# A change to a kernel

A Trainium2 kernel in Tile for eight cores. Each change is traced through the code before it is run; then its result is given, and at the end why.

## The inputs

From the reference program:

~~~python
kernel_name = 'mk_flamingo_gated_d1_seqx_r4_573a83'
~~~

The reference program's inputs, by name, type and shape, before any split over the cores:

~~~text
x: bfloat16 [16, 128, 256]
ctx_1024: bfloat16 [16, 128, 256]
g_xattn: bfloat16 [1]
g_ffn: bfloat16 [1]
L0_xattn_Wq: bfloat16 [256, 256]
L0_xattn_bq: bfloat16 [256]
L0_xattn_Wk: bfloat16 [256, 256]
L0_xattn_bk: bfloat16 [256]
L0_xattn_Wv: bfloat16 [256, 256]
L0_xattn_bv: bfloat16 [256]
L0_xattn_Wo: bfloat16 [256, 256]
L0_xattn_bo: bfloat16 [256]
L0_ffn_Wg: bfloat16 [256, 16]
L0_ffn_W1: bfloat16 [16, 256, 512]
L0_ffn_b1: bfloat16 [16, 512]
L0_ffn_W11: bfloat16 [16, 256, 512]
L0_ffn_b11: bfloat16 [16, 512]
L0_ffn_W2: bfloat16 [16, 512, 256]
L0_ffn_b2: bfloat16 [16, 256]
L0_ffn_Ws1: bfloat16 [256, 1024]
L0_ffn_bs1: bfloat16 [1024]
L0_ffn_Ws11: bfloat16 [256, 1024]
L0_ffn_bs11: bfloat16 [1024]
L0_ffn_Ws2: bfloat16 [1024, 256]
L0_ffn_bs2: bfloat16 [256]
~~~

## The kernel

This version passes the check below.

~~~python
import numpy as np
import concourse.bass as bass
import concourse.tile as tile
from concourse import mybir
from concourse.libnrt import (
    TRN2_NUM_CORES_PER_NODE as NODE,
    PhysicalAddress,
    get_dma_mask_from_physical,
    logical_to_physical_core_id,
)
from concourse.kernels.custom_comms.operand import DstId, remote_transfer
F32 = mybir.dt.float32
BF = mybir.dt.bfloat16
U16 = mybir.dt.uint16
U32 = mybir.dt.uint32
I32 = mybir.dt.int32
ALU = mybir.AluOpType
ACT = mybir.ActivationFunctionType
AX = mybir.AxisListType
C = 64
CAP = 64
NE = 16
G4 = 4
def input_shard_spec():
    a = ("core_a", "core_b", "hbm")
    return {"x": (a, None, None), "ctx_1024": (a, None, None)}
def _bf16_bits(a):
    return (np.ascontiguousarray(a, dtype=np.float32).view(np.uint32) >> 16).astype(np.uint16)
def kernel(tc, ins, outs):
    nc = tc.nc
    with tc.sbuf_pool(name="w", bufs=1) as wp, tc.sbuf_pool(name="s", bufs=1) as sp, \
            tc.psum_pool(name="ps", bufs=1) as pp:
        rx = sp.tile([128, G4, 2, 4, C], BF, name="rx")
        yr = sp.tile([128, 8, 256], BF, name="yr")
        every = sp.tile([128, 2, 8, 256], BF, name="every")
        with tc.collective(replica_groups=[list(range(8))], shared_outs=[rx[:], yr[:], every[:]], sems=5) as cc:
            with tc.manual_schedule():
                _body(tc, nc, ins, outs, wp, sp, pp, cc, rx, yr, every)
def _body(tc, nc, ins, outs, wp, sp, pp, cc, rx, yr, every):
    V, A, P, T, SP = nc.vector, nc.scalar, nc.gpsimd, nc.tensor, nc.sync
    out = outs[0]
    p = np.arange(128)
    ident = np.eye(128)
    cb_np = np.concatenate([ident, (p[:, None] < p[None, :]), np.ones((128, 128)),
                            np.broadcast_to(np.arange(1, 129), (128, 128)), p[:, None]], 1)
    cf_np = np.concatenate([(p[:, None] // 16 == np.arange(8)[None, :]), np.broadcast_to(np.arange(16), (128, 16)),
                            np.broadcast_to(np.arange(1, 385), (128, 384)), ident], 1).astype(np.float32)
    NB = cb_np.shape[1]
    cb_d = nc.inline_tensor(_bf16_bits(cb_np), name="cb16")
    cf_d = nc.inline_tensor(np.ascontiguousarray(cf_np), name="cf32")
    def st(shape, dt, name, bufs=None):
        if bufs:
            return sp.tile(shape, dt, name=name, tag=name, bufs=bufs)
        return sp.tile(shape, dt, name=name)
    def gen(dt=F32, tag="g", bufs=6):
        return pp.tile([128, 512] if dt == F32 else [128, 1024], dt, name=tag, tag=tag, bufs=bufs)
    def on_arms(f):
        for arm in tc.SwitchCoreId([mybir.EngineType.Pool], n=2 * NODE):
            phys_of = [logical_to_physical_core_id(lg, arm.node_id_4 & 1, trn_type="TRN2") for lg in range(NODE)]
            base = arm.logical % NODE
            base -= base % 8
            f(arm.logical % 8, phys_of[base:base + 8])
    def pick(ps, pd, n, taken):
        free = get_dma_mask_from_physical(ps, pd) & ~taken
        mine = [e for e in range(16) if free >> e & 1][:n]
        assert len(mine) == n
        return sum(1 << e for e in mine)
    def xfer(pd, mask, sem, src, dst):
        pa = PhysicalAddress.from_phys(pd)
        return remote_transfer(dst_ids=[DstId(rid=pa.rid, pnc=pa.pnc)], dma_engine_mask=mask, remote_sem=sem.sem, src=src, dst=dst)
    x = st([128, 2, 256], BF, "x")
    cx = st([128, 2, 256], BF, "cx")
    wraw = [st([128, 2, 256], BF, f"wraw{i}") for i in range(4)]
    cbu = st([128, NB], U16, "cb")
    cidu = st([128, 128], U16, "cid")
    cf = st([128, 536], F32, "cf")
    cb, idb = cbu[:].bitcast(BF), cidu[:].bitcast(BF)
    browa = st([128, 128], BF, "browa")
    browb = st([128, 128], BF, "browb")
    vpad = st([128, 256], BF, "vpad")
    gx = st([128, 2], BF, "gx")
    wg = st([128, 2, 16], BF, "wg")
    b2p = st([128, 256], BF, "b2p")
    b1p = st([128, 2, 512], BF, "b1p")
    ws1 = wp.tile([128, 2, 1024], BF, name="ws1")
    ws11 = wp.tile([128, 2, 1024], BF, name="ws11")
    ws2 = wp.tile([128, 8, 256], BF, name="ws2")
    w1 = wp.tile([128, 4, 2, 512], BF, name="w1")
    w11 = wp.tile([128, 4, 2, 512], BF, name="w11")
    w2 = wp.tile([128, 4, 4, 256], BF, name="w2")
    wz = st([128, 512], BF, "wz")
    nhalf = st([128, 2], F32, "nhalf")
    G = st([128, 2, 128], BF, "G")
    msk = st([128, 2, 128], BF, "msk")
    va = st([128, 2, 16, 17], BF, "va")
    def wload(eng, i, n):
        eng.dma_start(out=wraw[i][:], in_=ins["L0_xattn_" + n][:, :].rearrange("(k p) d -> p k d", p=128))
    def rows(eng, dst, name):
        eng.dma_start(out=dst, in_=ins["L0_" + name][:].rearrange("(t p) -> t p", p=128))
    V.memset(nhalf[:], -0.5)
    V.memset(wz[:], 0.0)
    V.memset(browa[:], 0.0)
    SP.dma_start(out=x[:], in_=ins["x"][:, :, :].rearrange("b t d -> t b d"))
    A.dma_start(out=cidu[:], in_=cb_d[:, 0:128])
    A.dma_start(out=cx[:], in_=ins["ctx_1024"][:, :, :].rearrange("b t d -> t b d"))
    wload(SP, 0, "Wk")
    wload(SP, 1, "Wq")
    rows(A, browa[2:4, :], "xattn_bk")
    rows(A, browa[0:2, :], "xattn_bq")
    rows(A, browa[4:6, :], "xattn_bv")
    SP.dma_start(out=cf[:, 0:24], in_=cf_d[:, 0:24])
    wload(SP, 2, "Wv")
    for t_ in (browb, vpad, b2p, G, msk):
        V.memset(t_[:], 0.0)
    P.dma_start(out=gx[:, 0:1], in_=ins["g_xattn"][:].unsqueeze(0).to_broadcast([128, 1]))
    P.dma_start(out=gx[:, 1:2], in_=ins["g_ffn"][:].unsqueeze(0).to_broadcast([128, 1]))
    P.dma_start(out=vpad[0:1, :], in_=ins["L0_xattn_bo"][:].unsqueeze(0))
    V.memset(G[:, :, 16:17], 1.0)
    V.memset(va[:, :, :, 16:17], 1.0)
    V.memset(b1p[:], 0.0)
    wload(SP, 3, "Wo")
    SP.dma_start(out=cbu[:], in_=cb_d[:, :])
    SP.dma_start(out=cf[:, 24:536], in_=cf_d[:, 24:536])
    SP.dma_start(out=wg[:], in_=ins["L0_ffn_Wg"][:, :].rearrange("(k p) e -> p k e", p=128))
    rows(SP, browb[0:8, :], "ffn_bs1")
    rows(SP, browb[8:16, :], "ffn_bs11")
    SP.dma_start(out=ws1[:], in_=ins["L0_ffn_Ws1"][:, :].rearrange("(k p) h -> p k h", p=128))
    SP.dma_start(out=ws11[:], in_=ins["L0_ffn_Ws11"][:, :].rearrange("(k p) h -> p k h", p=128))
    pid = SP.partition_id()
    e0 = (pid % G4) * 4
    for i, n in enumerate(["b1", "b11"]):
        SP.dma_start(out=browb[16 + 16 * i:32 + 16 * i, :], in_=ins["L0_ffn_" + n][bass.ds(e0, 4), :].rearrange("e (t p) -> (e t) p", p=128))
    SP.dma_start(out=ws2[:], in_=ins["L0_ffn_Ws2"][:, :].rearrange("(t p) d -> p t d", p=128))
    SP.dma_start(out=w1[:], in_=ins["L0_ffn_W1"][bass.ds(e0, 4)].rearrange("e (k p) h -> p e k h", p=128))
    SP.dma_start(out=w11[:], in_=ins["L0_ffn_W11"][bass.ds(e0, 4)].rearrange("e (k p) h -> p e k h", p=128))
    SP.dma_start(out=w2[:], in_=ins["L0_ffn_W2"][bass.ds(e0, 4)].rearrange("e (t p) d -> p e t d", p=128))
    SP.dma_start(out=b1p[0:16, 0, :], in_=ins["L0_ffn_b1"][:, :])
    SP.dma_start(out=b1p[0:16, 1, :], in_=ins["L0_ffn_b11"][:, :])
    tri_, ones_, iotac, ecol = (cb[:, 128:256], cb[:, 256:384], cb[:, 384:512], cb[:, 512:513])
    hmf, iota16, iotaf, idf = cf[:, 0:8], cf[:, 8:24], cf[:, 24:408], cf[:, 408:536]
    dmy = st([128, 1], F32, "dmy")
    A.activation(dmy[:], nhalf[:, 0:1], ACT.Exp)
    wps = gen()
    for _ in range(5):
        T.matmul(wps[:], lhsT=wz[:, 0:128], rhs=wz[:], start=True, stop=True)
    xn = st([128, 2, 256], BF, "xn")
    mva, rsa = st([128, 2, 2], F32, "mva"), st([128, 2], F32, "rsa")
    s6s = [st([128, 6], F32, f"s6{b}") for b in range(2)]
    for b in range(2):
        V.bn_stats(s6s[b][:], x[:, b, :])
    for b in range(2):
        V.bn_aggr(mva[:, b], s6s[b][:])
    V.tensor_scalar(rsa[:], mva[:, :, 1], 1e-5, None, op0=ALU.add)
    P.tensor_tensor(rsa[:], rsa[:], nhalf[:], op=ALU.pow)
    P.dma_start(out=b2p[0:16, :], in_=ins["L0_ffn_b2"][:, :])
    P.dma_start(out=b2p[16:17, :], in_=ins["L0_ffn_bs2"][:].unsqueeze(0))
    def tr4(src, dst, evac):
        t = gen(BF)
        for k in range(2):
            for o in range(2):
                T.transpose(t[:, k * 256 + o * 128:k * 256 + o * 128 + 128], src[:, o, k * 128:k * 128 + 128], idb)
        evac(dst[:], t[:, 0:512].rearrange("p (k t) -> p k t", k=2))
    wT = [st([128, 2, 256], BF, f"wT{i}") for i in range(4)]
    cT = st([128, 2, 256], BF, "cT")
    xT = st([128, 2, 256], BF, "xT")
    kT = st([128, 2, 256], BF, "kT")
    kM = st([128, 2, 8, 256], BF, "kM")
    qT = st([128, 2, 256], BF, "qT")
    bca = st([128, 6], F32, "bca")
    bvc = st([128, 2], BF, "bvc")
    tr4(cx, cT, A.copy)
    tr4(wraw[0], wT[0], V.tensor_copy)
    tr4(wraw[1], wT[1], A.copy)
    t = gen(BF)
    T.transpose(t[:, 0:128], browa[:], idb)
    V.tensor_copy(bca[:, 0:4], t[:, 0:4])
    def proj(wi, rhs):
        ts = []
        for o in range(2):
            t = gen()
            for k in range(2):
                T.matmul(t[:, 0:256], lhsT=wT[wi][:, k, o * 128:o * 128 + 128], rhs=rhs[:, k, :], start=k == 0, stop=k == 1)
            ts.append(t)
        return ts
    tk = proj(0, cT)
    for b in range(2):
        V.tensor_scalar(xn[:, b, :], x[:, b, :], mva[:, b, 0:1], rsa[:, b:b + 1], op0=ALU.subtract, op1=ALU.mult)
    for o in range(2):
        A.activation(kT[:, o, :], tk[o][:, 0:256], ACT.Identity, bias=bca[:, 2 + o:3 + o])
    tr4(xn, xT, V.tensor_copy)
    tq = proj(1, xT)
    for o in range(2):
        A.activation(qT[:, o, :], tq[o][:, 0:256], ACT.Identity, bias=bca[:, o:o + 1])
    for h in range(8):
        V.tensor_scalar(kM[:, :, h, :], kT[:], hmf[:, h:h + 1], None, op0=ALU.mult)
    def vproj():
        tr4(wraw[2], wT[2], A.copy)
    def vproj2():
        t = gen()
        for b in range(2):
            for k in range(2):
                T.matmul(t[:, b * 256:b * 256 + 256], lhsT=cT[:, k, b * 128:b * 128 + 128], rhs=wT[2][:, k, :], start=k == 0, stop=k == 1)
        A.copy(va[:, :, :, 0:16], t[:].rearrange("p (b h d) -> p b h d", b=2, h=16))
    x1 = st([128, 2, 256], F32, "x1")
    tg = st([128, 2], F32, "tg")
    nms, pTs, aos = {}, {}, {}
    def s_max(i):
        b, g = divmod(i, 4)
        s_ps = gen()
        T.matmul(s_ps[:].rearrange("p (h t) -> p h t", h=4), lhsT=qT[:, g // 2, b * 128:b * 128 + 128],
                 rhs=kM[:, g // 2, 4 * (g % 2):4 * (g % 2) + 4, b * 128:b * 128 + 128], start=True, stop=True)
        nm = st([128, 4], BF, "nm", 4)
        V.tensor_reduce(nm[:], s_ps[:].rearrange("p (h t) -> p h t", h=4), axis=AX.X, op=ALU.max, negate=True)
        nms[i] = nm
    def s_exp(i):
        b, g = divmod(i, 4)
        stp = gen()
        for h in range(4):
            T.matmul(stp[:, h * 128:h * 128 + 128], lhsT=kM[:, g // 2, 4 * (g % 2) + h, b * 128:b * 128 + 128],
                     rhs=qT[:, g // 2, b * 128:b * 128 + 128], start=h == 0, stop=False, skip_group_check=True)
        for h in range(4):
            T.matmul(stp[:, h * 128:h * 128 + 128], lhsT=nms[i][:, h:h + 1].to_broadcast([128, 128]), rhs=idb, start=False, stop=h == 3, skip_group_check=True)
        pT = st([128, 4, 128], BF, "pT", 4)
        A.activation(pT[:], stp[:].rearrange("p (h t) -> p h t", h=4), ACT.Exp, scale=0.25)
        pTs[i] = pT
    def av(i):
        b, g = divmod(i, 4)
        if g == 0:
            aos[b] = gen(tag="ao", bufs=2)
        for h in range(4):
            hh = 4 * g + h
            T.matmul(aos[b][:, hh * 17:hh * 17 + 17], lhsT=pTs[i][:, h, :], rhs=va[:, b, hh, :], start=True, stop=True)
    ats, atT, ops = {}, {}, {}
    def norm(b):
        rec = st([128, 16], F32, "rec", 2)
        aov = aos[b][:, 0:272].rearrange("p (h d) -> p h d", d=17)
        V.reciprocal(rec[:], aov[:, :, 16])
        at = st([128, 16, 16], BF, "at", 2)
        V.tensor_tensor(at[:], aov[:, :, 0:16], rec[:].unsqueeze(2).to_broadcast([128, 16, 16]), op=ALU.mult)
        ats[b] = at
    def wo_bias(b):
        o_ps = gen()
        T.matmul(o_ps[:, 0:256], lhsT=ones_, rhs=vpad[:], start=True, stop=False)
        for k in range(2):
            T.matmul(o_ps[:, 0:256], lhsT=bvc[:, k:k + 1].to_broadcast([128, 128]), rhs=wT[3][:, k, :], start=False, stop=False)
        ops[b] = o_ps
    def norm_t(b):
        t = gen(BF)
        for k in range(2):
            T.transpose(t[:, k * 128:k * 128 + 128], ats[b][:, 8 * k:8 * k + 8, :].rearrange("p h d -> p (h d)"), idb)
        aT = st([128, 2, 128], BF, "aT", 2)
        A.copy(aT[:], t[:, 0:256].rearrange("p (k t) -> p k t", k=2))
        atT[b] = aT
    def wo(b):
        for k in range(2):
            T.matmul(ops[b][:, 0:256], lhsT=atT[b][:, k, :], rhs=wT[3][:, k, :], start=False, stop=k == 1)
        V.scalar_tensor_tensor(x1[:, b, :], ops[b][:, 0:256], tg[:, 0:1], x[:, b, :], op0=ALU.mult, op1=ALU.add)
    xf = st([128, 2, 256], F32, "xf")
    xb = st([128, 2, 256], BF, "xb")
    xfT = st([128, 2, 2, 128], F32, "xfT")
    xbT = st([128, 2, 2, 128], BF, "xbT")
    o0 = st([128, 2, 16], F32, "o0")
    pos1 = st([128, 2, 16], BF, "pos1")
    wgf = st([128, 2, 16], F32, "wgf")
    S = st([128, 2, 16, C], BF, "S")
    Sg = st([128, 2, 16, C], BF, "Sg")
    mvb, rsb = st([128, 2, 2], F32, "mvb"), st([128, 2], F32, "rsb")
    m8s, lgs, xts = {}, {}, {}
    def ln2_a(b):
        s6 = st([128, 6], F32, "s6b", 2)
        V.bn_stats(s6[:], x1[:, b, :])
        V.bn_aggr(mvb[:, b], s6[:])
        V.tensor_scalar(rsb[:, b:b + 1], mvb[:, b, 1:2], 1e-5, None, op0=ALU.add)
        P.tensor_tensor(rsb[:, b:b + 1], rsb[:, b:b + 1], nhalf[:, 0:1], op=ALU.pow)
    def ln2_b(b):
        V.tensor_scalar(xf[:, b, :], x1[:, b, :], mvb[:, b, 0:1], rsb[:, b:b + 1], op0=ALU.subtract, op1=ALU.mult)
        P.tensor_copy(xb[:, b, :], xf[:, b, :])
    def ln2_t(b):
        t = gen()
        for k in range(2):
            T.transpose(t[:, k * 128:k * 128 + 128], xf[:, b, k * 128:k * 128 + 128], idf)
        A.copy(xfT[:, b], t[:, 0:256].rearrange("p (k t) -> p k t", k=2))
        xts[b] = t
    def ln2_t2(b):
        A.copy(xbT[:, b], xts[b][:, 0:256].rearrange("p (k t) -> p k t", k=2))
    def logits(b):
        lg = gen()
        for k in range(2):
            T.matmul(lg[:, 0:16], lhsT=xfT[:, b, k, :], rhs=wgf[:, k, :], start=k == 0, stop=k == 1)
        lgs[b] = lg
    def topk(b):
        lg = lgs[b]
        m8, i8 = st([128, 8], F32, "m8", 2), st([128, 8], U32, "i8", 2)
        i8f = st([128, 2], F32, "i8f", 2)
        V.max(m8[:], lg[:, 0:16])
        V.max_index(i8[:], m8[:], lg[:, 0:16])
        V.tensor_copy(i8f[:], i8[:, 0:2])
        V.tensor_scalar(o0[:, b], iota16, i8f[:, 0:1], None, op0=ALU.is_equal)
        V.scalar_tensor_tensor(msk[:, b, 0:16], iota16, i8f[:, 1:2], o0[:, b], op0=ALU.is_equal, op1=ALU.add)
        m8s[b] = m8
    pps = {}
    def position(b):
        t = gen()
        if b == 0:
            T.matmul(t[:, 0:16], lhsT=tri_, rhs=msk[:, 0, 0:16], start=True, stop=True)
        else:
            T.matmul(t[:, 0:16], lhsT=ones_, rhs=msk[:, 0, 0:16], start=True, stop=False)
            T.matmul(t[:, 0:16], lhsT=tri_, rhs=msk[:, 1, 0:16], start=False, stop=True)
        pps[b] = t
    def position2(b):
        V.scalar_tensor_tensor(pos1[:, b, :], pps[b][:, 0:16], 1.0, msk[:, b, 0:16], op0=ALU.add, op1=ALU.mult)
    def build_S(b, lo, hi):
        n = hi - lo
        V.tensor_tensor(S[:, b, lo:hi], pos1[:, b, lo:hi].unsqueeze(2).to_broadcast([128, n, C]),
                        iotac[:, 0:C].unsqueeze(1).to_broadcast([128, n, C]), op=ALU.is_equal)
    gk = st([128, 2, 2], F32, "gk")
    def gates(b):
        d = st([128, 2], F32, "d", 2)
        V.tensor_scalar(d[:, 0:1], m8s[b][:, 0:1], m8s[b][:, 1:2], None, op0=ALU.subtract)
        A.activation(d[:, 1:2], d[:, 0:1], ACT.Tanh, scale=0.5)
        g1 = st([128, 16], F32, "g1", 2)
        V.tensor_scalar(gk[:, b, 0:1], d[:, 1:2], 0.5, 0.5, op0=ALU.mult, op1=ALU.add)
        V.tensor_scalar(gk[:, b, 1:2], d[:, 1:2], -0.5, 0.5, op0=ALU.mult, op1=ALU.add)
        V.tensor_tensor(g1[:], msk[:, b, 0:16], o0[:, b], op=ALU.subtract)
        V.tensor_scalar(g1[:], g1[:], gk[:, b, 1:2], None, op0=ALU.mult)
        V.scalar_tensor_tensor(G[:, b, 0:16], o0[:, b], gk[:, b, 0:1], g1[:], op0=ALU.mult, op1=ALU.add)
    def build_Sg(b):
        P.tensor_tensor(Sg[:, b], S[:, b], G[:, b, 0:16].unsqueeze(2).to_broadcast([128, 16, C]), op=ALU.mult)
    bcb = st([128, 48], F32, "bcb")
    hs = st([128, 2, 8, 128], BF, "hs")
    def ffn1(dst, W1, W11, rhs, n, b1, b11, eng=None):
        t = gen()
        for k in range(2):
            T.matmul(t[:, 0:n], lhsT=W1(k), rhs=rhs(k), start=k == 0, stop=k == 1)
        for k in range(2):
            T.matmul(t[:, n:2 * n], lhsT=W11(k), rhs=rhs(k), start=k == 0, stop=k == 1)
        s = st([128, 256], BF, "sil", 4)
        A.activation(s[:, 0:n], t[:, 0:n], ACT.Silu, bias=b1)
        (eng or V).scalar_tensor_tensor(dst, t[:, n:2 * n], b11, s[:, 0:n], op0=ALU.add, op1=ALU.mult)
    def shared1(b, h, eng=None):
        ffn1(hs[:, b, h, :], lambda k: ws1[:, k, h * 128:h * 128 + 128], lambda k: ws11[:, k, h * 128:h * 128 + 128],
             lambda k: xbT[:, b, k, :], 128, bcb[:, h:h + 1], bcb[:, 8 + h:9 + h], eng)
    for i in range(10):
        if i < 8:
            s_max(i)
        if i == 0:
            vproj()
        if i == 1:
            vproj2()
        if i == 6:
            norm_t(0)
        if 1 <= i <= 8:
            s_exp(i - 1)
        if i == 1:
            A.activation(tg[:], gx[:], ACT.Tanh)
        if i >= 2:
            av(i - 2)
        if i == 2:
            tr4(wraw[3], wT[3], A.copy)
            t = gen(BF)
            T.transpose(t[:, 0:128], browa[:], idb)
            V.tensor_copy(bvc[:], t[:, 4:6])
        if i == 3:
            wo_bias(0)
        if i == 5:
            norm(0)
        if i == 6:
            wo(0)
            ln2_a(0)
            P.tensor_copy(wgf[:], wg[:])
            wo_bias(1)
        if i == 7:
            ln2_b(0)
        if i == 8:
            ln2_t(0)
            ln2_t2(0)
            A.activation(dmy[:], nhalf[:, 0:1], ACT.Silu)
    norm(1)
    logits(0)
    topk(0)
    norm_t(1)
    wo(1)
    t = gen(BF)
    T.transpose(t[:, 0:128], browb[:], idb)
    A.copy(bcb[:], t[:, 0:48])
    position(0)
    ln2_a(1)
    position2(0)
    build_S(0, 0, 8)
    ln2_b(1)
    ln2_t(1)
    logits(1)
    gates(0)
    for h in range(2):
        shared1(0, h)
    topk(1)
    position(1)
    for h in range(2, 4):
        shared1(0, h)
    position2(1)
    build_S(0, 8, 16)
    build_S(1, 0, 8)
    build_S(1, 8, 16)
    ln2_t2(1)
    gT = st([128, G4, 2, 4, C], BF, "gT")
    for c in range(2):
        for m in range(2):
            t = gen()
            for b in range(2):
                T.matmul(t[:], lhsT=xb[:, b, m * 128:m * 128 + 128], rhs=S[:, b, 8 * c:8 * c + 8].rearrange("p e s -> p (e s)"), start=b == 0, stop=b == 1)
            (V.tensor_copy if m else A.copy)(gT[:, 2 * c:2 * c + 2, m], t[:].rearrange("p (d l s) -> p d l s", d=2, l=4))
    def dispatch(r, phys):
        first = r - r % 4
        taken, tr = 0, []
        for d in range(4):
            mask = pick(phys[r], phys[first + d], 4, taken)
            taken |= mask
            tr.append(xfer(phys[first + d], mask, cc.sems[0], gT[:, d].rearrange("p m l s -> p (m l s)"), rx[:, r % 4].rearrange("p m l s -> p (m l s)")))
        cc.remote_dma_fused(tr)
    on_arms(dispatch)
    cc.wait_inc(cc.sems[0], 16, acquire=[rx[:]])
    acc = [gen(tag="ao", bufs=2) for _ in range(2)]
    for h in range(4, 8):
        shared1(0, h)
    gates(1)
    for b in range(2):
        build_Sg(b)
    GT = st([128, 2, 128], BF, "GT")
    for h in range(8):
        shared1(1, h)
        if h == 3:
            t = gen(BF)
            for b in range(2):
                T.transpose(t[:, b * 128:b * 128 + 128], G[:, b, :], idb)
            V.tensor_copy(GT[:], t[:, 0:256].rearrange("p (b t) -> p b t", b=2))
    nb, bse = st([128, 4], F32, "nb"), st([128, 2], F32, "bse")
    nbb = st([128, 1], BF, "nbb")
    t = gen()
    for b in range(2):
        T.matmul(t[:, 0:1], lhsT=msk[:, b, :], rhs=ones_[:, 0:1], start=b == 0, stop=b == 1)
    V.tensor_scalar(nb[:, 0:1], t[:, 0:1], -float(CAP), 0.0, op0=ALU.add, op1=ALU.max)
    V.tensor_scalar(nb[:, 1:2], nb[:, 0:1], 1 / 32, 0.484375, op0=ALU.mult, op1=ALU.add)
    V.tensor_scalar(nb[:, 2:3], nb[:, 1:2], 8388608.0, -8388608.0, op0=ALU.add, op1=ALU.add)
    V.tensor_copy(nbb[:], nb[:, 2:3])
    t = gen()
    T.matmul(t[:, 0:16], lhsT=nbb[:].to_broadcast([128, 128]), rhs=tri_[:, 0:16], start=True, stop=True)
    T.matmul(t[:, 16:17], lhsT=tri_, rhs=nbb[:], start=True, stop=True)
    T.matmul(t[:, 17:18], lhsT=ones_, rhs=nbb[:], start=True, stop=True)
    ux, tot = st([128, 16], F32, "ux"), st([128, 1], I32, "tot")
    xs = st([128, 2, 16], F32, "xs")
    xo = st([128, 2, 16], F32, "xo")
    xk = st([128, 2, 3], F32, "xk")
    V.tensor_scalar(ux[:], t[:, 0:16], 32.0, -float(CAP), op0=ALU.mult, op1=ALU.add)
    V.tensor_scalar(bse[:, 0:1], t[:, 16:17], 32.0, None, op0=ALU.mult)
    V.tensor_copy(tot[:], t[:, 17:18])
    V.tensor_scalar(bse[:, 1:2], nb[:, 2:3], 32.0, bse[:, 0:1], op0=ALU.mult, op1=ALU.add)
    V.tensor_tensor(xs[:], pos1[:], ux[:].unsqueeze(1).to_broadcast([128, 2, 16]), op=ALU.add)
    V.scalar_tensor_tensor(xs[:], pos1[:], float(CAP), xs[:], op0=ALU.is_gt, op1=ALU.mult)
    V.tensor_tensor(xo[:], xs[:], o0[:], op=ALU.mult)
    V.tensor_reduce(xk[:, :, 2], xs[:], axis=AX.X, op=ALU.add)
    V.tensor_reduce(xk[:, :, 0], xo[:], axis=AX.X, op=ALU.add)
    V.tensor_tensor(xk[:, :, 1], xk[:, :, 2], xk[:, :, 0], op=ALU.subtract)
    xw1 = [wp.tile([128, 2, 512], BF, name=f"xw1{j}") for j in range(4)]
    xw11 = [wp.tile([128, 2, 512], BF, name=f"xw11{j}") for j in range(4)]
    xw2 = [wp.tile([128, 4, 256], BF, name=f"xw2{j}") for j in range(4)]
    E1 = st([128, 128], BF, "E1")
    ea, eb = st([128, 128], BF, "ea"), st([128, 128], BF, "eb")
    eid = st([128, 4], I32, "eid")
    Se, Sge = st([128, 2, 128], BF, "Se"), st([128, 2, 128], BF, "Sge")
    gTe, SgTe = st([128, 2, 128], BF, "gTe"), st([128, 2, 128], BF, "SgTe")
    he, sle = st([128, 4, 128], BF, "he"), st([128, 128], BF, "sle", 2)
    yTe, ye = st([128, 2, 128], BF, "yTe"), st([128, 256], BF, "ye")
    def x_plan(r):
        it = iotaf[:, 128 * r:128 * r + 128]
        V.tensor_scalar(ea[:], it, bse[:, 0:1], None, op0=ALU.is_gt)
        V.scalar_tensor_tensor(E1[:], it, bse[:, 1:2], ea[:], op0=ALU.is_le, op1=ALU.mult)
        t = gen()
        T.matmul(t[:, 0:128], lhsT=ecol.to_broadcast([128, 128]), rhs=E1[:], start=True, stop=True)
        V.tensor_copy(eid[:], t[:, 0:128].rearrange("p (j s) -> p j s", s=32)[:, :, 0])
        for j in range(4):
            e = SP.value_load(eid[0:1, j:j + 1], min_val=0, max_val=NE - 1)
            SP.dma_start(out=xw1[j][:], in_=ins["L0_ffn_W1"][bass.ds(e, 1)].rearrange("e (k p) h -> p (e k) h", p=128))
            SP.dma_start(out=xw11[j][:], in_=ins["L0_ffn_W11"][bass.ds(e, 1)].rearrange("e (k p) h -> p (e k) h", p=128))
            SP.dma_start(out=xw2[j][:], in_=ins["L0_ffn_W2"][bass.ds(e, 1)].rearrange("e (t p) d -> p (e t) d", p=128))
    def x_sel(r):
        it = iotaf[:, 128 * r:128 * r + 128]
        for b in range(2):
            V.tensor_scalar(eb[:], it, xk[:, b, 0:1], None, op0=ALU.is_equal)
            V.scalar_tensor_tensor(Se[:, b], it, xk[:, b, 1:2], eb[:], op0=ALU.is_equal, op1=ALU.add)
            V.tensor_scalar(ea[:], it, xk[:, b, 1:2], gk[:, b, 1:2], op0=ALU.is_equal, op1=ALU.mult)
            V.scalar_tensor_tensor(Sge[:, b], eb[:], gk[:, b, 0:1], ea[:], op0=ALU.mult, op1=ALU.add)
    def x_gather():
        t = gen()
        for m in range(2):
            for b in range(2):
                T.matmul(t[:, m * 128:m * 128 + 128], lhsT=xb[:, b, m * 128:m * 128 + 128], rhs=Se[:, b], start=b == 0, stop=b == 1)
        A.copy(gTe[:], t[:, 0:256].rearrange("p (m s) -> p m s", m=2))
        t = gen(BF)
        for b in range(2):
            T.transpose(t[:, b * 128:b * 128 + 128], Sge[:, b], idb)
        V.tensor_copy(SgTe[:], t[:, 0:256].rearrange("p (b s) -> p b s", b=2))
    def x_ffn1(j):
        t = gen()
        for i, W in enumerate((xw1, xw11)):
            o = 128 * i
            T.matmul(t[:, o:o + 128], lhsT=b1p[:, i, j * 128:j * 128 + 128], rhs=E1[:], start=i == 0, stop=False, skip_group_check=True)
            for q in range(4):
                for k in range(2):
                    T.matmul(t[:, o + 32 * q:o + 32 * q + 32], lhsT=W[q][:, k, j * 128:j * 128 + 128], rhs=gTe[:, k, 32 * q:32 * q + 32],
                             start=False, stop=i == 1 and q == 3 and k == 1, skip_group_check=True)
        sl = st([128, 128], BF, "sle", 2)
        A.activation(sl[:], t[:, 0:128], ACT.Silu)
        V.tensor_tensor(he[:, j, :], t[:, 128:256], sl[:], op=ALU.mult)
    def x_ffn2():
        t = gen()
        for q in range(4):
            for m in range(2):
                for j in range(4):
                    T.matmul(t[:, m * 128 + 32 * q:m * 128 + 32 * q + 32], lhsT=xw2[q][:, j, m * 128:m * 128 + 128], rhs=he[:, j, 32 * q:32 * q + 32],
                             start=j == 0, stop=j == 3)
        A.copy(yTe[:], t[:, 0:256].rearrange("p (m s) -> p m s", m=2))
    def x_ffn3():
        t = gen(BF)
        for m in range(2):
            T.transpose(t[:, m * 128:m * 128 + 128], yTe[:, m], idb)
        V.tensor_copy(ye[:], t[:, 0:256])
    x_plan(0)
    x_sel(0)
    for b in range(2):
        T.matmul(acc[b][:, 0:256], lhsT=GT[:, b], rhs=b2p[:], start=True, stop=False)
        for h in range(8):
            T.matmul(acc[b][:, 0:256], lhsT=hs[:, b, h, :], rhs=ws2[:, h, :], start=False, stop=False)
    SgT = st([128, 8, 256], BF, "SgT")
    def sgt(q):
        t = gen(BF)
        for j in range(4):
            for b in range(2):
                T.transpose(t[:, j * 256 + b * 128:j * 256 + b * 128 + 128], Sg[:, b].rearrange("p e s -> p (e s)")[:, (4 * q + j) * 128:(4 * q + j) * 128 + 128], idb)
        A.copy(SgT[:, 4 * q:4 * q + 4], t[:].rearrange("p (j t) -> p j t", j=4))
    ys = [st([128, 2, 2, 256], BF, f"y{c}") for c in range(2)]
    def ret(half):
        def f(r, phys):
            first = r - r % 4
            taken, tr = 0, []
            for s in range(4):
                for par in range(2):
                    mask = pick(phys[r], phys[first + s], 2, taken)
                    taken |= mask
                    tr.append(xfer(phys[first + s], mask, cc.sems[1 + half], ys[s // 2][64 * (s % 2):64 * (s % 2) + 64, half, par, :],
                                   yr[64 * par:64 * par + 64, (r % 4) * 2 + half, :]))
            cc.remote_dma_fused(tr)
        on_arms(f)
    hx = {}
    def ex1(l, j):
        if j == 0:
            hx[l] = st([128, 4, 256], BF, "h", 3)
        ffn1(hx[l][:, j, :], lambda k: w1[:, l, k, j * 128:j * 128 + 128], lambda k: w11[:, l, k, j * 128:j * 128 + 128],
             lambda k: rx[:, :, k, l, :], 256, bcb[:, 16 + l * 4 + j:17 + l * 4 + j], bcb[:, 32 + l * 4 + j:33 + l * 4 + j])
    def ex2(l):
        yp = gen()
        for c in range(2):
            for j in range(4):
                T.matmul(yp[:, c * 256:c * 256 + 256], lhsT=hx[l][:, j, c * 128:c * 128 + 128], rhs=w2[:, l, j, :], start=j == 0, stop=j == 3)
        V.tensor_copy(ys[0][:, l // 2, l % 2, :], yp[:, 0:256])
        A.copy(ys[1][:, l // 2, l % 2, :], yp[:, 256:512])
    for l in range(4):
        ex1(l, 0)
        ex1(l, 1)
        if l > 0:
            ex2(l - 1)
            if l == 2:
                ret(0)
        ex1(l, 2)
        ex1(l, 3)
        if l == 0:
            x_gather()
        if l >= 2:
            sgt(l - 2)
    x_ffn1(0)
    x_ffn1(1)
    ex2(3)
    ret(1)
    for half in range(2):
        cc.wait_inc(cc.sems[1 + half], 16, acquire=[yr[:]])
    x_ffn1(2)
    x_ffn1(3)
    for b in range(2):
        for q in (0, 2, 4, 6):
            T.matmul(acc[b][:, 0:256], lhsT=SgT[:, q, b * 128:b * 128 + 128], rhs=yr[:, q, :], start=False, stop=False)
    x_ffn2()
    x_ffn3()
    mine = st([128, 2, 256], BF, "mine")
    def send(b):
        def f(r, phys):
            n = 16 if r < 4 else 8
            cc.remote_dma_fused([xfer(phys[0], pick(phys[r], phys[0], n, 0), cc.sems[3 + b], mine[:, b, :], every[:, b, r, :])])
            if r == 0:
                cc.wait_inc(cc.sems[3 + b], 4 * 16 + 4 * 8, acquire=[every[:, b]])
        on_arms(f)
    for b in range(2):
        T.matmul(acc[b][:, 0:256], lhsT=SgTe[:, b], rhs=ye[:], start=False, stop=False)
        for q in (1, 3, 5, 7):
            T.matmul(acc[b][:, 0:256], lhsT=SgT[:, q, b * 128:b * 128 + 128], rhs=yr[:, q, :], start=False, stop=q == 7)
        V.scalar_tensor_tensor(mine[:, b, :], acc[b][:, 0:256], tg[:, 1:2], x1[:, b, :], op0=ALU.mult, op1=ALU.add)
        send(b)
    for b in range(2):
        SP.dma_start(out=out[:, :, :].rearrange("(r b) t d -> b t r d", b=2)[b], in_=every[:, b], cond=pid == 0)
~~~

## The check

Each version is built for the chip and then run in the instruction-level simulator with its race detector on. The run must end, and the outputs must be finite and agree with the reference within bounds. A version can fail by a data race, a semaphore race, a deadlock, NaN or inf, wrong values, a read of memory that it has not written, or a refusal by the build. The simulator fills memory that was never written with NaN and refuses most reads of bytes that still belong to an earlier tile. Tile gives a tile its slot at its first write; tiles of one tag take their slots in the order in which the code first writes them, while other ready work may be reordered; a deadlock over slots is found when the kernel is built.

## Change 1, to the kernel above

~~~diff
--- before.py
+++ after.py
@@ -97,7 +97,9 @@
         eng.dma_start(out=wraw[i][:], in_=ins["L0_xattn_" + n][:, :].rearrange("(k p) d -> p k d", p=128))
     def rows(eng, dst, name):
         eng.dma_start(out=dst, in_=ins["L0_" + name][:].rearrange("(t p) -> t p", p=128))
+    dmy = st([128, 1], F32, "dmy")
     V.memset(nhalf[:], -0.5)
+    A.activation(dmy[:], nhalf[:, 0:1], ACT.Exp)
     V.memset(wz[:], 0.0)
     V.memset(browa[:], 0.0)
     SP.dma_start(out=x[:], in_=ins["x"][:, :, :].rearrange("b t d -> t b d"))
@@ -138,11 +140,11 @@
     SP.dma_start(out=b1p[0:16, 1, :], in_=ins["L0_ffn_b11"][:, :])
     tri_, ones_, iotac, ecol = (cb[:, 128:256], cb[:, 256:384], cb[:, 384:512], cb[:, 512:513])
     hmf, iota16, iotaf, idf = cf[:, 0:8], cf[:, 8:24], cf[:, 24:408], cf[:, 408:536]
-    dmy = st([128, 1], F32, "dmy")
-    A.activation(dmy[:], nhalf[:, 0:1], ACT.Exp)
     wps = gen()
-    for _ in range(5):
-        T.matmul(wps[:], lhsT=wz[:, 0:128], rhs=wz[:], start=True, stop=True)
+    def warm(n):
+        for _ in range(n):
+            T.matmul(wps[:], lhsT=wz[:, 0:128], rhs=wz[:], start=True, stop=True)
+    warm(6)
     xn = st([128, 2, 256], BF, "xn")
     mva, rsa = st([128, 2, 2], F32, "mva"), st([128, 2], F32, "rsa")
     s6s = [st([128, 6], F32, f"s6{b}") for b in range(2)]
@@ -168,12 +170,6 @@
     qT = st([128, 2, 256], BF, "qT")
     bca = st([128, 6], F32, "bca")
     bvc = st([128, 2], BF, "bvc")
-    tr4(cx, cT, A.copy)
-    tr4(wraw[0], wT[0], V.tensor_copy)
-    tr4(wraw[1], wT[1], A.copy)
-    t = gen(BF)
-    T.transpose(t[:, 0:128], browa[:], idb)
-    V.tensor_copy(bca[:, 0:4], t[:, 0:4])
     def proj(wi, rhs):
         ts = []
         for o in range(2):
@@ -182,17 +178,28 @@
                 T.matmul(t[:, 0:256], lhsT=wT[wi][:, k, o * 128:o * 128 + 128], rhs=rhs[:, k, :], start=k == 0, stop=k == 1)
             ts.append(t)
         return ts
+    tr4(wraw[0], wT[0], V.tensor_copy)
+    tr4(cx, cT, A.copy)
+    tr4(wraw[1], wT[1], A.copy)
+    warm(1)
+    t = gen(BF)
+    T.transpose(t[:, 0:128], browa[:], idb)
+    for b in range(2):
+        V.tensor_scalar(xn[:, b, :], x[:, b, :], mva[:, b, 0:1], rsa[:, b:b + 1], op0=ALU.subtract, op1=ALU.mult)
+    V.tensor_copy(bca[:], t[:, 0:6])
     tk = proj(0, cT)
-    for b in range(2):
-        V.tensor_scalar(xn[:, b, :], x[:, b, :], mva[:, b, 0:1], rsa[:, b:b + 1], op0=ALU.subtract, op1=ALU.mult)
+    tr4(xn, xT, V.tensor_copy)
+    V.tensor_copy(bvc[:], bca[:, 4:6])
     for o in range(2):
         A.activation(kT[:, o, :], tk[o][:, 0:256], ACT.Identity, bias=bca[:, 2 + o:3 + o])
-    tr4(xn, xT, V.tensor_copy)
+    warm(1)
     tq = proj(1, xT)
     for o in range(2):
         A.activation(qT[:, o, :], tq[o][:, 0:256], ACT.Identity, bias=bca[:, o:o + 1])
-    for h in range(8):
-        V.tensor_scalar(kM[:, :, h, :], kT[:], hmf[:, h:h + 1], None, op0=ALU.mult)
+    def kmask(o, lo, hi):
+        for h in range(lo, hi):
+            V.tensor_scalar(kM[:, o, h, :], kT[:, o], hmf[:, h:h + 1], None, op0=ALU.mult)
+    kmask(0, 0, 8)
     def vproj():
         tr4(wraw[2], wT[2], A.copy)
     def vproj2():
@@ -343,6 +350,8 @@
     for i in range(10):
         if i < 8:
             s_max(i)
+        if i < 2:
+            kmask(1, 4 * i, 4 * i + 4)
         if i == 0:
             vproj()
         if i == 1:
@@ -357,17 +366,18 @@
             av(i - 2)
         if i == 2:
             tr4(wraw[3], wT[3], A.copy)
-            t = gen(BF)
-            T.transpose(t[:, 0:128], browa[:], idb)
-            V.tensor_copy(bvc[:], t[:, 4:6])
         if i == 3:
             wo_bias(0)
+            P.tensor_copy(wgf[:], wg[:])
+        if i == 4:
+            t = gen(BF)
+            T.transpose(t[:, 0:128], browb[:], idb)
+            A.copy(bcb[:], t[:, 0:48])
         if i == 5:
             norm(0)
         if i == 6:
             wo(0)
             ln2_a(0)
-            P.tensor_copy(wgf[:], wg[:])
             wo_bias(1)
         if i == 7:
             ln2_b(0)
@@ -379,26 +389,26 @@
     logits(0)
     topk(0)
     norm_t(1)
+    position(0)
     wo(1)
-    t = gen(BF)
-    T.transpose(t[:, 0:128], browb[:], idb)
-    A.copy(bcb[:], t[:, 0:48])
-    position(0)
     ln2_a(1)
     position2(0)
     build_S(0, 0, 8)
+    for h in range(3):
+        shared1(0, h, P)
     ln2_b(1)
     ln2_t(1)
+    build_S(0, 8, 16)
+    gates(0)
     logits(1)
-    gates(0)
-    for h in range(2):
-        shared1(0, h)
+    for h in range(3, 5):
+        shared1(0, h, P)
     topk(1)
     position(1)
-    for h in range(2, 4):
-        shared1(0, h)
+    cnt = gen()
+    for b in range(2):
+        T.matmul(cnt[:, 0:1], lhsT=msk[:, b, :], rhs=ones_[:, 0:1], start=b == 0, stop=b == 1)
     position2(1)
-    build_S(0, 8, 16)
     build_S(1, 0, 8)
     build_S(1, 8, 16)
     ln2_t2(1)
@@ -420,46 +430,36 @@
     on_arms(dispatch)
     cc.wait_inc(cc.sems[0], 16, acquire=[rx[:]])
     acc = [gen(tag="ao", bufs=2) for _ in range(2)]
-    for h in range(4, 8):
-        shared1(0, h)
-    gates(1)
-    for b in range(2):
-        build_Sg(b)
-    GT = st([128, 2, 128], BF, "GT")
-    for h in range(8):
-        shared1(1, h)
-        if h == 3:
-            t = gen(BF)
-            for b in range(2):
-                T.transpose(t[:, b * 128:b * 128 + 128], G[:, b, :], idb)
-            V.tensor_copy(GT[:], t[:, 0:256].rearrange("p (b t) -> p b t", b=2))
+    for h in range(5, 8):
+        shared1(0, h, P)
+    def shared2(b):
+        for h in range(8):
+            T.matmul(acc[b][:, 0:256], lhsT=hs[:, b, h, :], rhs=ws2[:, h, :], start=h == 0, stop=False)
+    shared1(1, 0)
     nb, bse = st([128, 4], F32, "nb"), st([128, 2], F32, "bse")
     nbb = st([128, 1], BF, "nbb")
-    t = gen()
-    for b in range(2):
-        T.matmul(t[:, 0:1], lhsT=msk[:, b, :], rhs=ones_[:, 0:1], start=b == 0, stop=b == 1)
-    V.tensor_scalar(nb[:, 0:1], t[:, 0:1], -float(CAP), 0.0, op0=ALU.add, op1=ALU.max)
+    ux, tot = st([128, 16], F32, "ux"), st([128, 1], I32, "tot")
+    xs = st([128, 2, 16], F32, "xs")
+    xo = st([128, 2, 16], F32, "xo")
+    xk = st([128, 2, 3], F32, "xk")
+    V.tensor_scalar(nb[:, 0:1], cnt[:, 0:1], -float(CAP), 0.0, op0=ALU.add, op1=ALU.max)
+    shared1(1, 1)
     V.tensor_scalar(nb[:, 1:2], nb[:, 0:1], 1 / 32, 0.484375, op0=ALU.mult, op1=ALU.add)
+    shared1(1, 2)
     V.tensor_scalar(nb[:, 2:3], nb[:, 1:2], 8388608.0, -8388608.0, op0=ALU.add, op1=ALU.add)
+    shared1(1, 3)
     V.tensor_copy(nbb[:], nb[:, 2:3])
+    shared2(0)
     t = gen()
     T.matmul(t[:, 0:16], lhsT=nbb[:].to_broadcast([128, 128]), rhs=tri_[:, 0:16], start=True, stop=True)
     T.matmul(t[:, 16:17], lhsT=tri_, rhs=nbb[:], start=True, stop=True)
     T.matmul(t[:, 17:18], lhsT=ones_, rhs=nbb[:], start=True, stop=True)
-    ux, tot = st([128, 16], F32, "ux"), st([128, 1], I32, "tot")
-    xs = st([128, 2, 16], F32, "xs")
-    xo = st([128, 2, 16], F32, "xo")
-    xk = st([128, 2, 3], F32, "xk")
+    shared1(1, 4)
+    V.tensor_scalar(bse[:, 0:1], t[:, 16:17], 32.0, None, op0=ALU.mult)
     V.tensor_scalar(ux[:], t[:, 0:16], 32.0, -float(CAP), op0=ALU.mult, op1=ALU.add)
-    V.tensor_scalar(bse[:, 0:1], t[:, 16:17], 32.0, None, op0=ALU.mult)
     V.tensor_copy(tot[:], t[:, 17:18])
+    shared1(1, 5)
     V.tensor_scalar(bse[:, 1:2], nb[:, 2:3], 32.0, bse[:, 0:1], op0=ALU.mult, op1=ALU.add)
-    V.tensor_tensor(xs[:], pos1[:], ux[:].unsqueeze(1).to_broadcast([128, 2, 16]), op=ALU.add)
-    V.scalar_tensor_tensor(xs[:], pos1[:], float(CAP), xs[:], op0=ALU.is_gt, op1=ALU.mult)
-    V.tensor_tensor(xo[:], xs[:], o0[:], op=ALU.mult)
-    V.tensor_reduce(xk[:, :, 2], xs[:], axis=AX.X, op=ALU.add)
-    V.tensor_reduce(xk[:, :, 0], xo[:], axis=AX.X, op=ALU.add)
-    V.tensor_tensor(xk[:, :, 1], xk[:, :, 2], xk[:, :, 0], op=ALU.subtract)
     xw1 = [wp.tile([128, 2, 512], BF, name=f"xw1{j}") for j in range(4)]
     xw11 = [wp.tile([128, 2, 512], BF, name=f"xw11{j}") for j in range(4)]
     xw2 = [wp.tile([128, 4, 256], BF, name=f"xw2{j}") for j in range(4)]
@@ -470,18 +470,27 @@
     gTe, SgTe = st([128, 2, 128], BF, "gTe"), st([128, 2, 128], BF, "SgTe")
     he, sle = st([128, 4, 128], BF, "he"), st([128, 128], BF, "sle", 2)
     yTe, ye = st([128, 2, 128], BF, "yTe"), st([128, 256], BF, "ye")
-    def x_plan(r):
-        it = iotaf[:, 128 * r:128 * r + 128]
-        V.tensor_scalar(ea[:], it, bse[:, 0:1], None, op0=ALU.is_gt)
-        V.scalar_tensor_tensor(E1[:], it, bse[:, 1:2], ea[:], op0=ALU.is_le, op1=ALU.mult)
-        t = gen()
-        T.matmul(t[:, 0:128], lhsT=ecol.to_broadcast([128, 128]), rhs=E1[:], start=True, stop=True)
-        V.tensor_copy(eid[:], t[:, 0:128].rearrange("p (j s) -> p j s", s=32)[:, :, 0])
+    eps = {}
+    def x_plan_a(r):
+        V.tensor_scalar(ea[:], iotaf[:, 128 * r:128 * r + 128], bse[:, 0:1], None, op0=ALU.is_gt)
+    def x_plan_b(r):
+        V.scalar_tensor_tensor(E1[:], iotaf[:, 128 * r:128 * r + 128], bse[:, 1:2], ea[:], op0=ALU.is_le, op1=ALU.mult)
+        eps[r] = gen()
+        T.matmul(eps[r][:, 0:128], lhsT=ecol.to_broadcast([128, 128]), rhs=E1[:], start=True, stop=True)
+    def x_plan_c(r):
+        V.tensor_copy(eid[:], eps[r][:, 0:128].rearrange("p (j s) -> p j s", s=32)[:, :, 0])
         for j in range(4):
             e = SP.value_load(eid[0:1, j:j + 1], min_val=0, max_val=NE - 1)
             SP.dma_start(out=xw1[j][:], in_=ins["L0_ffn_W1"][bass.ds(e, 1)].rearrange("e (k p) h -> p (e k) h", p=128))
             SP.dma_start(out=xw11[j][:], in_=ins["L0_ffn_W11"][bass.ds(e, 1)].rearrange("e (k p) h -> p (e k) h", p=128))
             SP.dma_start(out=xw2[j][:], in_=ins["L0_ffn_W2"][bass.ds(e, 1)].rearrange("e (t p) d -> p (e t) d", p=128))
+    def x_slots():
+        V.tensor_tensor(xs[:], pos1[:], ux[:].unsqueeze(1).to_broadcast([128, 2, 16]), op=ALU.add)
+        V.scalar_tensor_tensor(xs[:], pos1[:], float(CAP), xs[:], op0=ALU.is_gt, op1=ALU.mult)
+        V.tensor_tensor(xo[:], xs[:], o0[:], op=ALU.mult)
+        V.tensor_reduce(xk[:, :, 2], xs[:], axis=AX.X, op=ALU.add)
+        V.tensor_reduce(xk[:, :, 0], xo[:], axis=AX.X, op=ALU.add)
+        V.tensor_tensor(xk[:, :, 1], xk[:, :, 2], xk[:, :, 0], op=ALU.subtract)
     def x_sel(r):
         it = iotaf[:, 128 * r:128 * r + 128]
         for b in range(2):
@@ -524,12 +533,24 @@
         for m in range(2):
             T.transpose(t[:, m * 128:m * 128 + 128], yTe[:, m], idb)
         V.tensor_copy(ye[:], t[:, 0:256])
-    x_plan(0)
-    x_sel(0)
-    for b in range(2):
-        T.matmul(acc[b][:, 0:256], lhsT=GT[:, b], rhs=b2p[:], start=True, stop=False)
-        for h in range(8):
-            T.matmul(acc[b][:, 0:256], lhsT=hs[:, b, h, :], rhs=ws2[:, h, :], start=False, stop=False)
+    shared1(1, 6)
+    x_plan_a(0)
+    shared1(1, 7)
+    x_plan_b(0)
+    shared2(1)
+    x_plan_c(0)
+    gates(1)
+    for b in range(2):
+        build_Sg(b)
+    GT = st([128, 2, 128], BF, "GT")
+    def gate_bias():
+        t = gen(BF)
+        for b in range(2):
+            T.transpose(t[:, b * 128:b * 128 + 128], G[:, b, :], idb)
+        V.tensor_copy(GT[:], t[:, 0:256].rearrange("p (b t) -> p b t", b=2))
+    def gate_bias2():
+        for b in range(2):
+            T.matmul(acc[b][:, 0:256], lhsT=GT[:, b], rhs=b2p[:], start=False, stop=False)
     SgT = st([128, 8, 256], BF, "SgT")
     def sgt(q):
         t = gen(BF)
@@ -573,9 +594,16 @@
         ex1(l, 2)
         ex1(l, 3)
         if l == 0:
+            gate_bias()
+            x_slots()
+        if l == 1:
+            gate_bias2()
+            x_sel(0)
+        if l == 2:
+            sgt(0)
             x_gather()
-        if l >= 2:
-            sgt(l - 2)
+        if l == 3:
+            sgt(1)
     x_ffn1(0)
     x_ffn1(1)
     ex2(3)
@@ -584,10 +612,10 @@
         cc.wait_inc(cc.sems[1 + half], 16, acquire=[yr[:]])
     x_ffn1(2)
     x_ffn1(3)
+    x_ffn2()
     for b in range(2):
         for q in (0, 2, 4, 6):
             T.matmul(acc[b][:, 0:256], lhsT=SgT[:, q, b * 128:b * 128 + 128], rhs=yr[:, q, :], start=False, stop=False)
-    x_ffn2()
     x_ffn3()
     mine = st([128, 2, 256], BF, "mine")
     def send(b):
~~~

### Trace

1. Hunks in order.
- `dmy` and its Exp move up, right after the `nhalf` memset.
- The five dummy matmuls into `wps` become `warm(n)`: six at once, then one more at two later places. PSUM tag "g", 6 slots.
- `tr4(wraw[0])` goes before `tr4(cx)`. The `browa` transpose now copies six columns to `bca`, and `bvc` is cast from `bca[:, 4:6]`; `xn` is computed earlier.
- The `kM` masking is split by `o`: `kmask(0, 0, 8)`, then `kmask(1, ...)` at i = 0 and 1.
- `wgf` moves to i = 3; `bcb` moves to i = 4; the old `bvc` transpose goes.
- `position(0)` moves before `wo(1)`. `shared1(0, h)` for h = 0..7 gains the argument `P` and is regrouped as 3, 2 and 3.
- `cnt` is a new "g" tile, written after `position(1)` and read much later.
- `shared2(b)` opens the `acc[b]` groups; `gate_bias2` adds the GT term with `start=False`.
- `x_plan` splits into a, b and c; `x_slots` and `x_sel` move into the l loop, and `x_gather`, already in it, moves from l = 0 to l = 2; `x_ffn2` moves before the even-q accumulation.

2. Early Exp. `V.memset(nhalf[:], -0.5)` stands before `A.activation(dmy[:], nhalf[:, 0:1], ACT.Exp)`, so the source is written, and `dmy` is declared on the line above the memset. Closed.

3. Does holding `wps` over later "g" tiles lock the slots? Order of first writes: `wps` 1, `tr4(wraw[0])` 2, `tr4(cx)` 3, `tr4(wraw[1])` 4, `browa` 5, `tk[0]` 6, `tk[1]` 7. The last `warm(1)` stands after `tk[1]` and after `tr4(xn, xT)`, tile 8. Strict rotation would make `tk[1]` wait on a slot whose last user stands behind it on TensorE. The passing code settles whether slots rotate: `wo_bias(0)` at i = 3 opens `ops[0]`, used until `wo(0)` at i = 6. Between them come two tiles at i = 4, two at i = 5, and `norm_t`'s, `s_max`'s and `s_exp`'s at i = 6: seven. Rotation over six would have locked there, so a free slot is taken instead. Tile 2 is freed by the copy into `wT[0]`, which depends on nothing later, so `tk[1]` can have it; tile 8 can take tile 3's. No lock.

4. `wps` contents: each matmul has `start=True, stop=True` and nothing reads it. `wz` is zeroed before the first. Harmless.

5. `bca` and `bvc`. `V.tensor_copy(bca[:], t[:, 0:6])` takes six transposed rows of `browa`: 0:2 bq, 2:4 bk, 4:6 bv, all loaded by `rows`. `bca` is [128, 6], so the shape fits. `bvc` is first read by `wo_bias(0)`. bf16 to fp32 and back loses nothing. Fine.

6. `xn` before the copy: `mva` and `rsa` are written above by `bn_aggr` and the Pool `pow`. Fine.

7. `kmask`. `s_max(i)` reads `kM[:, g // 2, ...]`. For i = 0..3, g // 2 is 0 or 1: i = 0 and 1 give 0, i = 2 and 3 give 1. `kmask(1, 0, 4)` is issued at i = 0 and `kmask(1, 4, 8)` at i = 1, both before `s_max(2)`, which wants heads 0..3 of o = 1, and `s_max(3)`, which wants 4..7. Shapes: `kM[:, o, h, :]` and `kT[:, o]` are both [128, 256]. Closed by the order of the loop body.

8. `bcb` at i = 4 comes from `browb`, whose rows are queued on SP much earlier; its first reader is `shared1(0, 0, P)` after the loop. `wgf` at i = 3 precedes `logits(0)`. Both are written before they are read.

9. What does `shared1(0, h, P)` build? For h = 0: `ffn1(hs[:, b, h, :], ..., 128, bcb[:, h:h + 1], bcb[:, 8 + h:9 + h], eng)` with eng = `P`, which is `nc.gpsimd`. Inside `ffn1`, `t = gen()`, and `gen` returns `pp.tile(...)`, where `pp` is `tc.psum_pool`. Four matmuls fill `t[:, 0:128]` and `t[:, 128:256]`. ScalarE then writes `s` from `t[:, 0:n]`. The last line is `(eng or V).scalar_tensor_tensor(dst, t[:, n:2 * n], b11, s[:, 0:n], op0=ALU.add, op1=ALU.mult)`.

With eng = `P` this is a GpSimd instruction whose first tensor input is `t[:, 128:256]`, a PSUM operand.

10. Does anything copy that half to SBUF first? No line between the matmuls and the product does so, and the diff does not touch `ffn1`. Did the earlier version use this argument? There every call was `shared1(0, h)` or `shared1(1, h)`, so `eng` was None and VectorE ran; the passing kernel never exercised the parameter. Its other Pool compute instructions (`rsa`, `rsb`, `xb`, `wgf`, `Sg`) have SBUF operands only. The Trainium skill's PSUM page states that GpSimd has no PSUM read or write port, and that a GpSimd op with a PSUM operand fails the compiler back end's verifier. Eight instructions, h = 0..7, break this, with no dependence on data or schedule.

11. `cnt`: written after `position(1)`, read by `V.tensor_scalar(nb[:, 0:1], cnt[:, 0:1], ...)` after `shared1(1, 0)`. It stays live over the four gT tiles and four `ffn1` tiles, holding one of six slots, and by step 3 the others circulate. `msk` is complete after `topk(1)`. No fault here.

12. `acc`. `shared2(b)` has `start=h == 0`, so the first matmul clears the bank's bits; GT, yr and SgTe follow with `start=False`, and q = 7 has `stop`. `acc[0]` and `acc[1]` are separate full-bank tiles. `gate_bias2` at l = 1 comes after `gate_bias` at l = 0 writes `GT`, and `b2p` is loaded early. Same sum, reordered.

13. Overflow path. `x_plan_a` reads `bse[:, 0:1]`, and `x_plan_b` reads `bse[:, 1:2]`, written after `shared1(1, 5)`. `x_slots` at l = 0 makes `xk`, `x_sel` reads it at l = 1, and `gk` for b = 1 comes from `gates(1)` before the loop. `x_gather` at l = 2 follows `x_sel`. `x_ffn1` needs `E1` and `gTe`, both ready. `sgt(0)` and `sgt(1)` precede the accumulation that reads `SgT`. In order.

14. Weighing. The data order, slots and accumulation groups hold up. The one fault is the Pool `scalar_tensor_tensor` reading PSUM. It is met while the instruction is built or verified, before any simulated cycle, so it comes ahead of any run-time symptom. The forecast is a refusal by the build because an engine without a PSUM port is given a PSUM operand.

Verdict before the run: the build refuses it (chance of passing: 3 in 100).

### Result

The version was refused by the build.

~~~text
ValueError: I-542: Engine Pool is invalid for TensorScalarPtr instruction. Must be DVE. A scalar_tensor_tensor runs only on the Vector engine (DVE), and the compiler refuses the program. Use nc.vector.scalar_tensor_tensor
~~~

## Trying a fix

Steps 9 and 10 named the instruction: `shared1(0, h, P)` hands Pool the `scalar_tensor_tensor` in `ffn1`. I-542 rejects that opcode on Pool, ahead of the PSUM rule. A repair must satisfy both: ScalarE moves the biased half to SBUF and Pool only multiplies, which keeps the offload.

~~~diff
--- before.py
+++ after.py
@@ -344,5 +344,10 @@
         s = st([128, 256], BF, "sil", 4)
         A.activation(s[:, 0:n], t[:, 0:n], ACT.Silu, bias=b1)
-        (eng or V).scalar_tensor_tensor(dst, t[:, n:2 * n], b11, s[:, 0:n], op0=ALU.add, op1=ALU.mult)
+        if eng is None:
+            V.scalar_tensor_tensor(dst, t[:, n:2 * n], b11, s[:, 0:n], op0=ALU.add, op1=ALU.mult)
+        else:
+            u = st([128, 256], BF, "lin", 4)
+            A.activation(u[:, 0:n], t[:, n:2 * n], ACT.Identity, bias=b11)
+            eng.tensor_tensor(dst, u[:, 0:n], s[:, 0:n], op=ALU.mult)
     def shared1(b, h, eng=None):
         ffn1(hs[:, b, h, :], lambda k: ws1[:, k, h * 128:h * 128 + 128], lambda k: ws11[:, k, h * 128:h * 128 + 128],
~~~

Pool now gets only a bf16 `tensor_tensor` on SBUF operands, the form `build_Sg` already uses, while ScalarE reads PSUM. The four `lin` slots take 2 KiB per partition. New risks are one more bf16 rounding in eight hidden blocks of batch 0, and a fault elsewhere in the large reordering that the refusal hid. The PSUM slots and accumulation groups look sound, so a pass is likely. Chance of passing: 86 in 100.

The patched version passed the check.

The pass confirms that Pool runs the product once ScalarE has added the bias into `u`; the patched version was not run on a chip. It cures the fault and keeps all eight products on Pool. It gives up the fused form: each adds a ScalarE activation and rounds the biased half to bf16. No other printed call passes `P` to `shared1`. No hunk was tested alone.

## Why change 1 failed

The message supplies the deciding rule: the build accepts a `scalar_tensor_tensor` on the Vector engine alone, whatever memory its operands are in. The same line stood in the passing kernel, where every call left `eng` at None, so `(eng or V)` chose VectorE. The PSUM operand is a separate violation by the Trainium skill's PSUM page; the message does not report it.

On a chip. The build refuses this version, so no program exists and nothing reaches a chip.

The trace in hindsight. Steps 9 and 10 decided it: they named the right line and the right eight calls. The ground was only half of the matter. Step 14 blames "an engine without a PSUM port is given a PSUM operand", while the message refuses the instruction on Pool whatever its operands. The PSUM violation is true by the PSUM page but is not what was reported.

Step 3 counts seven tiles in the passing code, with two at i = 4, and that count holds there. The changed loop has three at i = 4, from `s_max(4)`, `s_exp(3)` and the moved `browb` transpose, which makes eight and leaves the argument as it was.

The pass of the patched version settles the slot, `cnt` and `acc` doubts for this simulator's check.

To carry over. When a call begins to pass another engine into a parameter that was always left at its default, check both that the engine has that instruction at all and that it can reach each operand's memory.
